# A change to a kernel

A Trainium2 kernel in raw Bass. Each change is traced through the code before it is run; then its result is given, and at the end why.

## The inputs

The reference program's inputs, by name, type and shape:

~~~text
x: float32 [1, 64, 128]
ctx_1024: float32 [1, 6272, 128]
L0_xattn_in_proj_weight: float32 [384, 128]
L0_xattn_in_proj_bias: float32 [384]
L0_xattn_out_proj_weight: float32 [128, 128]
L0_xattn_out_proj_bias: float32 [128]
L0_xattn_lambda_q1: float32 [4]
L0_xattn_lambda_k1: float32 [4]
L0_xattn_lambda_q2: float32 [4]
L0_xattn_lambda_k2: float32 [4]
L0_attn_w_q: float32 [128, 128]
L0_attn_w_k: float32 [128, 128]
L0_attn_w_v: float32 [128, 128]
L0_attn_w_o: float32 [128, 128]
L0_attn_rel_bias_table: float32 [32, 16]
L0_ffn_rw1: float32 [128, 512]
L0_ffn_rb1: float32 [512]
L0_ffn_rw2: float32 [512, 8]
L0_ffn_rb2: float32 [8]
L0_ffn_ew1: float32 [8, 128, 512]
L0_ffn_eb1: float32 [8, 512]
L0_ffn_ew2: float32 [8, 512, 128]
L0_ffn_eb2: float32 [8, 128]
~~~

## The kernel

This version passes the check below. Parts that the changes do not touch are left out, as marked.

~~~python
from contextlib import ExitStack
import numpy as np
import concourse.bass as bass
from concourse import mybir
F32 = mybir.dt.float32
F16 = mybir.dt.float16
U32 = mybir.dt.uint32
ALU = mybir.AluOpType
ACT = mybir.ActivationFunctionType
AX = mybir.AxisListType
P = 128
T = 64
S = 6272
D = 128
H = 16
HD = D // H
SUB = HD // 2
GROUPS = H // 2
GD = 2 * HD
BLK = 32
CHUNKS = 7
CK = S // CHUNKS
HALF = CK // 2
KT = S // P
TPC = KT // CHUNKS
ENTRY_TILES = [2, 2, 2, 1]
ENTRY0 = [0, 2, 4, 6]
EPC = len(ENTRY_TILES)
COLS = 2 * 2 * T
PER_SLOT = EPC * CHUNKS + 1
MROW = EPC * CHUNKS
RING = 3
PROBS = 8
VW = HD + 1
SCALE_IN = 16.0
MSCALE = SCALE_IN * SCALE_IN
EPS = 1e-5
LAMBDA_INIT = 0.8 - 0.6
E = 8
FH = 512
FC = FH // P
LEAD = 6
A_COLS = dict(wq=D, wk=D, ident=P, x=D, bias=3, maskq=4)
B_COLS = dict(wv=D, sel=2 * VW, vb=D, bo=D, lamq=2 * SUB, lamk=2 * SUB, wo=D, awq=D, awk=D, awv=D, awo=D,
              maskk=H // 2, tri=E * E, pair=T, flip=P)
D_COLS = dict(table=H, onehot=2 * T - 1, blk=FC * P, blk8=E * T, rb1=P, eb1=4 * P, parsel=P, eb2=4 * D, ones=P, rb2=E)
def offsets(cols):
    out, at = {}, 0
    for k, n in cols.items():
        out[k] = (at, at + n)
        at += n
    return out, at
A_AT, A_N = offsets(A_COLS)
B_AT, B_N = offsets(B_COLS)
D_AT, D_N = offsets(D_COLS)
def perceiver_layer(nc, a_in, ctx_in, b_in, ew1_in, ew2_in, rw1_in, rw2_in, d_in, bias_scratch, out):
    with ExitStack() as ctx:
        def sb(name, shape, dt=F32):
            return ctx.enter_context(nc.sbuf_tensor(name, shape, dt))
        def sem(name):
            return ctx.enter_context(nc.semaphore(name))
        wa = sb("wa", [P, A_N])
        wb = sb("wb", [P, B_N])
        wd = sb("wd", [32, D_N])
        ctxT = sb("ctxT", [P, S])
        khi = sb("khi", [P, S], F16)
        klo = sb("klo", [P, S], F16)
        kst = sb("kst", [P, 2, S], F16)
        qs = sb("qs", [P, GROUPS, COLS], F16)
        vall = sb("vall", [P, GROUPS, KT, 2 * VW])
        vcur = sb("vcur", [P, 2, KT, 2 * VW])
        probs = sb("probs", [P, PROBS, 2 * COLS])
        accs = sb("accs", [P, GROUPS, COLS])
        ew1 = sb("ew1", [P, E * FH])
        ew2 = ctxT[:, 0:E * FC * D]
        rw1 = sb("rw1", [P, FH])
        rw2 = sb("rw2", [P, FC * E])
        ident16 = sb("ident16", [P, P], F16)
        wk16 = sb("wk16", [P, D])
        bk16 = sb("bk16", [P, 1])
# ... lines 81 to 84 left out
        power = sb("power", [T, 1])
        xn = sb("xn", [T, D])
        xnT = sb("xnT", [P, T])
        qf = sb("qf", [P, T])
        qhi = sb("qhi", [P, T], F16)
        qlo = sb("qlo", [P, T], F16)
        qbd = sb("qbd", [P, 2, 4, T], F16)
        mx = sb("mx", [P, 2, 2, CHUNKS])
        negmax = sb("negmax", [P, 2])
        negmax16 = sb("negmax16", [P, 2, 2], F16)
# ... lines 95 to 140 left out
        y = sb("y", [T, D])
        def a_(k):
            return wa[:, A_AT[k][0]:A_AT[k][1]]
        def b_(k, n=P):
            return wb[0:n, B_AT[k][0]:B_AT[k][1]]
        def d_(k, n):
            return wd[0:n, D_AT[k][0]:D_AT[k][1]]
        ident = a_("ident")
        p1 = ctx.enter_context(nc.psum_tensor("p1", [P, 2, 2, 512], F32))
        ring = ctx.enter_context(nc.psum_tensor("ring", [P, RING, 512], F32))
        acc = ctx.enter_context(nc.psum_tensor("acc", [P, 512], F32))
        a_in_s = sem("a_loaded")
        b_in_s = sem("b_loaded")
        d_in_s = sem("d_loaded")
        ffn_in = sem("ffn_weights_loaded")
        ctx_in_s = [sem(f"ctx_loaded{c}") for c in range(CHUNKS)]
        kst_in = [[sem(f"keys_stacked{p}_{c}") for c in range(CHUNKS)] for p in range(2)]
        q0_in = sem("queries_stacked0")
        q_in = sem("queries_stacked")
        v_in = [sem(f"values_in{p}") for p in range(2)]
        qs_zero = sem("qs_zeroed")
        kst_zero = sem("kst_zeroed")
        kst_set = sem("kst_rows_set")
        ones_set = sem("ones_set")
        ln_s = sem("ln_steps")
        veps_done = sem("variance_with_eps")
        power_set = sem("power_set")
        xn_done = sem("xn_done")
        xnT_ps = sem("xnT_in_psum")
        xnT_done = sem("xnT_done")
        q_ps = sem("q_in_psum")
        id16_done = sem("ident16_done")
        wk_done = sem("wk_scaled")
        qsplit = sem("q_split_steps")
        qbd_done = sem("qbd_done")
        klo_done = sem("klo_done")
        p1_full = sem("pass1_full")
        p1_empty = sem("pass1_reduced")
# ... lines 179 to 233 left out
        def chunk_no(g, c, h):
            return 2 * CHUNKS * g + 2 * c + h
        def entry_no(g, c, e):
            return PER_SLOT * (g + 1) + EPC * c + e
        def products_done(g):
            return PROBS + EPC * CHUNKS * (g + 1)
        def stacked(it, par, ahead_by):
            return (it + (par + ahead_by) // 2 + 1) * 4 * 16
        def bank(i):
            return p1[:, i // 2, i % 2, :] if i < 4 else ring[:, i - 4, :] if i < 7 else acc[:, :]
        po = bank(4)[0:T, 0:2 * H * VW].rearrange("p (h s v) -> p h s v", h=H, s=2)
        pv = bank(4)[0:T, 0:H * VW].rearrange("p (h v) -> p h v", h=H)
        sc = bank(6).rearrange("p (h k) -> p h k", h=H // 2)
        ALL_READ = PER_SLOT * (GROUPS + 1) - 1
        def expert_bias(pe):
            pe.wait_ge(p1_empty, chunk_no(GROUPS, 0, 0))
            for b in range(4):
                pe.matmul(bank(b), d_("eb1", 8)[:, P * b:P * b + P], d_("blk8", 8), start=True, stop=False,
                          skip_group_check=True)
        def tail_pe(pe):
            pe.wait_ge(act_done, ALL_READ)
            for g in range(GROUPS):
                if g in (0, GROUPS - 1):
                    pe.wait_ge(acc_free, GROUPS + (g > 0))
                for h in range(2):
                    for s in range(2):
# ... lines 260 to 267 left out
            pe.wait_ge(attn_done, 1)
            pe.transpose(bank(5)[:, 0:T], attn[:, :], ident[0:T, 0:T]).then_inc(attnT_ps, 1)
            pe.wait_ge(attnT_done, 1)
            pe.matmul(bank(7)[0:T, 0:D], attnT[:, :], b_("wo"), start=True, stop=True).then_inc(proj1_ps, 1)
            pe.wait_ge(xn_done, 2)
            pe.transpose(bank(5)[:, 0:T], xn[:, :], ident[0:T, 0:T]).then_inc(xnT_ps, 1)
            pe.wait_ge(xnT_done, 2)
            pe.matmul(bank(4)[:, 0:T], b_("awq"), x1T[:, 0, :], start=True, stop=True)
            pe.matmul(bank(4)[:, T:2 * T], b_("awk"), x1T[:, 0, :], start=True, stop=True).then_inc(qk_ps, 1)
# ... lines 277 to 339 left out
        def tail_act(act):
            act.wait_ge(vbd_ones, 2)
            act.wait_ge(v_ps, 1)
            for h2 in range(2):
                r = T * h2
                nc.scalar.copy(vbd[r:r + T, :, h2, 0:HD],
                               bank(7)[r:r + T, 0:D].rearrange("p (n h v) -> p n h v", h=2, v=HD)[:, :, h2, :]
                               ).then_inc(vbd_done, 1)
            act.wait_ge(ssub_done, 1)
            nc.scalar.activation(sexp[:, :, :], ssub[:, :, :], ACT.Exp).then_inc(sexp_done, 1)
            act.wait_ge(pT_ps, 1)
            nc.scalar.copy(pT[:, 2:4, :, :].rearrange("p a b t -> p (a b t)"), bank(7)[:, 0:2 * P]).then_inc(pT_done, 1)
            act.wait_ge(hr_ps, 1)
            nc.scalar.activation(hr[:, :, :].rearrange("p f t -> p (f t)"), bank(6), ACT.Relu).then_inc(hr_done, 1)
            for b in range(4):
                act.wait_ge(he_ps, b + 1)
                nc.scalar.activation(hs[:, b, :], bank(b), ACT.Relu).then_inc(hs_done, 1)
                if b == 1:
                    act.wait_ge(gate_s, 3)
                    nc.scalar.activation(lexp[:, :], lsub[:, :], ACT.Exp).then_inc(lexp_done, 1)
        def deviation(pool, n):
            pool.wait_ge(ln_s, 3 * n + 2)
            nc.gpsimd.tensor_scalar(veps[:, :], mv[:, 1:2], EPS, None, ALU.add).then_inc(veps_done, 1)
            pool.wait_ge(veps_done, n + 1)
            nc.gpsimd.tensor_tensor(rstd[:, :], veps[:, :], power[:, :], ALU.pow).then_inc(ln_s, 1)
        def layer_norm(dve, x, n):
            nc.vector.bn_stats(stats[:, :], x).then_inc(ln_s, 1)
            dve.wait_ge(ln_s, 3 * n + 1)
            nc.vector.bn_aggr(mv[:, :], stats[:, :]).then_inc(ln_s, 1)
            dve.wait_ge(ln_s, 3 * n + 3)
            nc.vector.tensor_scalar(xn[:, :], x, mv[:, 0:1], rstd[:, 0:1],
                                    ALU.subtract, ALU.mult).then_inc(xn_done, 1)
        def tail_dve(dve):
# ... lines 373 to 400 left out
            nc.vector.tensor_tensor(ssub[:, :, :], sc, smx[:, :].unsqueeze(2).to_broadcast([P, H // 2, T]),
                                    ALU.subtract).then_inc(ssub_done, 1)
            dve.wait_ge(pT_ps, 1)
            nc.vector.tensor_copy(pT[:, 0:2, :, :].rearrange("p a b t -> p (a b t)"), bank(5)[:, 0:2 * P]).then_inc(pT_done, 1)
# ... lines 405 to 407 left out
            nc.vector.tensor_tensor(attn2[:, :].rearrange("p (h v) -> p h v", h=H), pv[:, :, 0:HD],
                                    rec2[:, :].unsqueeze(2).to_broadcast([T, H, HD]), ALU.mult).then_inc(attn2_done, 1)
            dve.wait_ge(attn2T_ps, 1)
            nc.vector.tensor_copy(attn2T[:, :], bank(5)[:, 0:T]).then_inc(attn2T_done, 1)
            dve.wait_ge(proj2_ps, 1)
            nc.vector.tensor_tensor(x2[:, :], bank(4)[0:T, 0:D], x1[:, :], ALU.add).then_inc(x2_done, 1)
            dve.wait_ge(x2_done, 1)
            layer_norm(dve, x2[:, :], 2)
            dve.wait_ge(xnT_ps, 3)
            nc.vector.tensor_copy(x2T[:, :, :], bank(5)[:, 0:T].unsqueeze(1).to_broadcast([P, 2, T])).then_inc(xnT_done, 1)
            dve.wait_ge(lg_ps, 1)
            nc.vector.tensor_copy(lg[:, :], bank(5)[:, 0:E]).then_inc(gate_s, 1)
            dve.wait_ge(gate_s, 1)
            nc.vector.tensor_reduce(lmx[:, :], lg[:, :], AX.X, ALU.max).then_inc(gate_s, 1)
            dve.wait_ge(gate_s, 2)
            nc.vector.tensor_scalar(lsub[:, :], lg[:, :], lmx[:, 0:1], None, ALU.subtract).then_inc(gate_s, 1)
            other = lg[:, :].unsqueeze(1).to_broadcast([P, E, E])
            own = lg[:, :].unsqueeze(2).to_broadcast([P, E, E])
# ... lines 426 to 428 left out
            nc.vector.tensor_tensor(eqt[:, :, :].rearrange("p a b -> p (a b)"), eq[:, :, :].rearrange("p a b -> p (a b)"),
                                    b_("tri"), ALU.mult).then_inc(gate_s, 1)
            dve.wait_ge(gate_s, 6)
            nc.vector.tensor_tensor(ahead[:, :, :], gt[:, :, :], eqt[:, :, :], ALU.add).then_inc(gate_s, 1)
            dve.wait_ge(gate_s, 7)
            nc.vector.tensor_reduce(rank[:, :], ahead[:, :, :], AX.X, ALU.add).then_inc(gate_s, 1)
            dve.wait_ge(gate_s, 8)
            dve.wait_ge(lexp_done, 1)
            nc.vector.scalar_tensor_tensor(out=sel2[:, :], in0=rank[:, :], scalar=2.0, in1=lexp[:, :],
                                           op0=ALU.is_lt, op1=ALU.mult).then_inc(gate_s, 1)
            dve.wait_ge(gate_s, 9)
            nc.vector.tensor_reduce(den[:, :], sel2[:, :], AX.X, ALU.add).then_inc(gate_s, 1)
            dve.wait_ge(gate_s, 10)
            nc.vector.reciprocal(rden[:, :], den[:, :]).then_inc(gate_s, 1)
            dve.wait_ge(gate_s, 11)
            for e2 in range(2):
                r = T * e2
                nc.vector.tensor_scalar(gate[r:r + T, :], sel2[r:r + T, :].rearrange("p (b a) -> p b a", a=2)[:, :, e2],
                                        rden[r:r + T, 0:1], None, ALU.mult).then_inc(gate_done, 1)
            dve.wait_ge(gate_done, 2)
            dve.wait_ge(eo_ps, 1)
            nc.vector.tensor_tensor(gated[:, :, :], bank(7).rearrange("p (b d) -> p b d", b=4),
                                    gate[:, :].unsqueeze(2).to_broadcast([P, 4, D]), ALU.mult).then_inc(gated_done, 1)
            dve.wait_ge(y_ps, 1)
            nc.vector.tensor_tensor(y[:, :], bank(4)[0:T, 0:D], x2[:, :], ALU.add).then_inc(y_done, 1)
        @block.sync
        def _(sp):
            def stack_keys(g, c, par):
                for b in range(4):
                    src = (khi, khi, klo, klo)[b]
                    sp.dma_start(kst[BLK * b + 1:BLK * b + 1 + GD, par, CK * c:CK * c + CK],
                                 src[GD * g:GD * g + GD, CK * c:CK * c + CK]).then_inc(kst_in[par][c], 16)
            def stack_queries(g, s):
                for b in range(4):
                    sp.dma_start(qs[BLK * b + 1:BLK * b + 1 + GD, g, :],
                                 qbd[GD * g:GD * g + GD, b % 2, :, :].rearrange("p a t -> p (a t)")).then_inc(s, 16)
            sp.dma_start(wa[:, :], a_in).then_inc(a_in_s, 16)
            sp.wait_ge(qs_zero, 1)
            sp.wait_ge(qbd_done, 2)
            stack_queries(0, q0_in)
            sp.wait_ge(kst_set, 2)
            for c in range(CHUNKS):
                sp.wait_ge(klo_done, 2 * c + 2)
                stack_keys(0, c, 0)
                if c == 0:
                    for g in range(1, GROUPS):
                        stack_queries(g, q_in)
            for c in range(CHUNKS):
                stack_keys(1, c, 1)
            sp.wait_ge(act_done, 28)
            for g in range(2):
                sp.dma_start(vcur[:, g, :, :], vall[:, g, :, :]).then_inc(v_in[g], 16)
            sp.wait_ge(rel_sb, 1)
            sp.dma_start(bias_scratch, relT[:, :]).then_inc(rel_out, 16)
            sp.wait_ge(rel_out, 16)
            n = 2 * T - 1
            for half in range(2):
                src = bass.AP(bias_scratch.tensor, bias_scratch.offset + half * (H // 2) * n,
                              [[1, T], [n, H // 2], [1, T]])
                sp.dma_start(relb[T * half:T * half + T, :, :], src).then_inc(rel_in, 16)
            for g in range(GROUPS - 2):
                for c in range(CHUNKS):
                    sp.wait_ge(lg_full, entry_no(g, c, EPC))
                    stack_keys(g + 2, c, g % 2)
                sp.wait_ge(probs_free, products_done(g))
                sp.dma_start(vcur[:, g % 2, :, :], vall[:, g + 2, :, :]).then_inc(v_in[g % 2], 16)
            sp.wait_ge(y_done, 1)
            sp.dma_start(out, y[:, :]).then_inc(out_done, 16)
            sp.wait_ge(out_done, 16)
        @block.gpsimd
        def _(pool):
            nc.gpsimd.memset(power[:, :], -0.5).then_inc(power_set, 1)
            nc.gpsimd.memset(qs[:, :, :].rearrange("p g n -> p (g n)").bitcast(U32), 0).then_inc(qs_zero, 1)
            nc.gpsimd.memset(kst[:, 1, :].bitcast(U32), 0).then_inc(kst_zero, 1)
            pool.wait_ge(kst_zero, 2)
            nc.gpsimd.memset(kst[0:1, 0, :], MSCALE).then_inc(kst_set, 1)
            nc.gpsimd.memset(kst[0:1, 1, :], MSCALE).then_inc(kst_set, 1)
            nc.gpsimd.memset(vall[:, :, :, :].rearrange("p g t v -> p (g t v)"), 1.0).then_inc(ones_set, 1)
            nc.gpsimd.memset(vbd[:, :, :, :].rearrange("p a b v -> p (a b v)"), 0.0).then_inc(vbd_zero, 1)
            pool.wait_ge(vbd_zero, 1)
            for h2 in range(2):
                nc.gpsimd.memset(vbd[T * h2:T * h2 + T, :, h2, HD:VW], 1.0).then_inc(vbd_ones, 1)
            pool.wait_ge(power_set, 1)
            deviation(pool, 0)
            nc.gpsimd.memset(spare[:, :], 0.0).then_inc(probs_free, PROBS)
            for n in (1, 2):
                deviation(pool, n)
        @block.scalar
        def _(act):
            for c in range(CHUNKS):
                act.dma_start(ctxT[:, CK * c:CK * c + CK], ctx_in[:, CK * c:CK * c + CK]).then_inc(ctx_in_s[c], 16)
            act.dma_start(wb[:, :], b_in).then_inc(b_in_s, 16)
            act.dma_start(wd[:, :], d_in).then_inc(d_in_s, 16)
            act.wait_ge(wk_done, 2)
            for u in range(2 * CHUNKS):
                act.wait_ge(lg_full, u + 1)
                nc.scalar.activation(khi[:, HALF * u:HALF * u + HALF], ring[:, u % RING, 0:HALF],
                                     ACT.Identity, bias=bk16[:, :]).then_inc(act_done, 1)
            act.wait_ge(ones_set, 1)
            for c in range(CHUNKS):
                for j, (t0, nt) in enumerate(((0, 4), (4, 3))):
                    i = 2 * CHUNKS + 2 * c + j
                    act.wait_ge(lg_full, i + 1)
                    for t in range(nt):
                        last = nc.scalar.copy(
                            vall[:, :, TPC * c + t0 + t, :].rearrange("p g (h v) -> p g h v", v=VW)[:, :, :, 0:HD],
                            ring[:, i % RING, P * t:P * t + P].rearrange("p (g h v) -> p g h v", g=GROUPS, v=HD))
                    last.then_inc(act_done, 1)
            for dst, src in ((ew1, ew1_in), (ew2, ew2_in), (rw1, rw1_in), (rw2, rw2_in)):
                act.dma_start(dst[:, :], src).then_inc(ffn_in, 16)
            def max_row(g):
                act.wait_ge(lg_full, entry_no(g - 1, CHUNKS, 1))
                nc.scalar.copy(qs[0:1, bass.ds(g, 1), :].rearrange("p g n -> p (g n)"),
                               ring[0:1, MROW % RING, 0:COLS]).then_inc(act_done, 1)
            def slot(g, par, last):
                for c in range(CHUNKS):
                    for e in range(EPC):
                        k = EPC * c + e
                        n = COLS * ENTRY_TILES[e]
                        act.wait_ge(lg_full, entry_no(g, c, e + 1))
                        act.wait_ge(probs_free, EPC * CHUNKS * g + k + 1)
                        nc.scalar.activation(probs[:, (EPC * CHUNKS * par + k) % PROBS, 0:n],
                                             ring[:, k % RING, 0:n], ACT.Exp,
                                             scale=SUB ** -0.5 / MSCALE).then_inc(act_done, 1)
                if not last:
                    max_row(g + 1)
            max_row(0)
            with act.Fori(0, (GROUPS - 2) // 2) as it:
                for par in range(2):
                    slot(2 * it + par, par, False)
            slot(GROUPS - 2, 0, False)
            act.wait_ge(lam_s, 2)
            nc.scalar.activation(lame[:, :], lamd[:, :], ACT.Exp).then_inc(lam_e, 1)
            slot(GROUPS - 1, 1, True)
            tail_act(act)
        @block.vector
        def _(dve):
            nc.vector.memset(kst[:, 0, :].bitcast(U32), 0).then_inc(kst_zero, 1)
            nc.vector.memset(acc[:, 0:COLS], 0.0).then_inc(acc_free, 1)
            dve.wait_ge(a_in_s, 16)
            nc.vector.bn_stats(stats[:, :], a_("x")[0:T, :]).then_inc(ln_s, 1)
            nc.vector.tensor_scalar(wk16[:, :], a_("wk"), SCALE_IN, None, ALU.mult).then_inc(wk_done, 1)
            nc.vector.tensor_scalar(bk16[:, :], a_("bias")[:, 1:2], SCALE_IN, None, ALU.mult).then_inc(wk_done, 1)
            dve.wait_ge(ln_s, 1)
            nc.vector.bn_aggr(mv[:, :], stats[:, :]).then_inc(ln_s, 1)
            nc.vector.tensor_copy(ident16[:, :], ident).then_inc(id16_done, 1)
            dve.wait_ge(ln_s, 3)
            nc.vector.tensor_scalar(xn[:, :], a_("x")[0:T, :], mv[:, 0:1], rstd[:, 0:1],
                                    ALU.subtract, ALU.mult).then_inc(xn_done, 1)
            dve.wait_ge(xnT_ps, 1)
            nc.vector.tensor_copy(xnT[:, :], p1[:, 0, 0, 0:T]).then_inc(xnT_done, 1)
            dve.wait_ge(q_ps, 1)
            nc.vector.tensor_scalar(qf[:, :], p1[:, 0, 1, 0:T], a_("bias")[:, 0:1], SCALE_IN,
                                    ALU.add, ALU.mult).then_inc(qsplit, 1)
            dve.wait_ge(qsplit, 1)
            nc.vector.tensor_copy(qhi[:, :], qf[:, :]).then_inc(qsplit, 1)
            dve.wait_ge(qsplit, 2)
            nc.vector.tensor_tensor(qlo[:, :], qf[:, :], qhi[:, :], ALU.subtract).then_inc(qsplit, 1)
            dve.wait_ge(qsplit, 3)
            for n, part in enumerate((qhi, qlo)):
                nc.vector.tensor_tensor(qbd[:, n, :, :], part[:, :].unsqueeze(1).to_broadcast([P, 4, T]),
                                        a_("maskq").unsqueeze(2).to_broadcast([P, 4, T]),
                                        ALU.mult).then_inc(qbd_done, 1)
            def low_keys(u):
                dve.wait_ge(act_done, u + 1)
                nc.vector.scalar_tensor_tensor(
                    out=klo[:, HALF * u:HALF * u + HALF], in0=ring[:, u % RING, 0:HALF], scalar=bk16[:, 0:1],
                    in1=khi[:, HALF * u:HALF * u + HALF], op0=ALU.add, op1=ALU.subtract).then_inc(klo_done, 1)
            def chunk_max(g, c, h, par):
                dve.wait_ge(p1_full, chunk_no(g, c, h) + 1)
                nc.vector.tensor_reduce(mx[:, par, h, c:c + 1], p1[:, h, :, 0:HALF], AX.XY,
                                        ALU.max).then_inc(p1_empty, 1)
            def group_max(g, par):
                dve.wait_ge(p1_empty, chunk_no(g, CHUNKS, 0))
                nc.vector.tensor_reduce(negmax[:, :], mx[:, par, :, :], AX.X, ALU.max,
                                        negate=True).then_inc(nm_raw, 1)
                dve.wait_ge(nm_raw, g + 1)
                nc.vector.tensor_scalar(negmax16[:, par, :], negmax[:, :], 1.0 / MSCALE, None,
                                        ALU.mult).then_inc(m_ready, 1)
            def save_sums(g):
                dve.wait_ge(probs_free, products_done(g))
                nc.vector.tensor_copy(accs[:, bass.ds(g, 1), :].rearrange("p g n -> p (g n)"),
                                      acc[:, 0:COLS]).then_inc(acc_free, 1)
            for u in range(LEAD):
                low_keys(u)
            for c in range(CHUNKS):
                for h in range(2):
# ... lines 616 to 623 left out
            def lambda_dots():
                dve.wait_ge(b_in_s, 16)
                nc.vector.tensor_tensor(lamp[:, :, :].rearrange("p a b -> p (a b)"), b_("lamq", T), b_("lamk", T),
                                        ALU.mult).then_inc(lam_s, 1)
                dve.wait_ge(lam_s, 1)
                nc.vector.tensor_reduce(lamd[:, :], lamp[:, :, :], AX.X, ALU.add).then_inc(lam_s, 1)
                nc.vector.memset(coef[:, 0:1], 1.0 - LAMBDA_INIT).then_inc(coef_done, 1)
                nc.vector.tensor_tensor(xbo[:, :], a_("x")[0:T, :], b_("bo", T), ALU.add).then_inc(xbo_done, 1)
            def lambda_coefficients():
                dve.wait_ge(lam_e, 1)
                nc.vector.tensor_tensor(lamx[:, :], lame[:, 1:2], lame[:, 0:1], ALU.subtract).then_inc(lam_s, 1)
                dve.wait_ge(lam_s, 3)
                nc.vector.tensor_scalar(coef[:, 1:2], lamx[:, :], -LAMBDA_INIT, 1.0 - LAMBDA_INIT,
                                        ALU.add, ALU.mult).then_inc(coef_done, 1)
                dve.wait_ge(coef_done, 2)
                nc.vector.tensor_scalar(vsc[:, :], coef[:, 1:2], 1.0 - LAMBDA_INIT, None,
                                        ALU.add).then_inc(lam_s, 1)
                dve.wait_ge(lam_s, 4)
                nc.vector.tensor_scalar(vbt[:, :], b_("vb", T), vsc[:, 0:1], None, ALU.mult).then_inc(vbt_done, 1)
            def slot(g, par, last, last_but_one):
                for c in range(CHUNKS):
                    if c < CHUNKS - 1 and not last:
                        for h in range(2):
                            chunk_max(g + 1, c + 1, h, 1 - par)
                    if c == CHUNKS - 1 and not last:
                        group_max(g + 1, 1 - par)
                        if not last_but_one:
                            for h in range(2):
                                chunk_max(g + 2, 0, h, par)
                save_sums(g)
# ... lines 654 to 660 left out
            tail_dve(dve)
        @block.tensor
        def _(pe):
            pe.wait_ge(xn_done, 1)
            pe.transpose(p1[:, 0, 0, 0:T], xn[:, :], ident[0:T, 0:T]).then_inc(xnT_ps, 1)
            pe.wait_ge(xnT_done, 1)
            pe.matmul(p1[:, 0, 1, 0:T], a_("wq"), xnT[:, :], start=True, stop=True).then_inc(q_ps, 1)
            def project_keys(u):
                if u % 2 == 0:
                    pe.wait_ge(ctx_in_s[u // 2], 16)
                if u >= RING:
                    pe.wait_ge(klo_done, u - RING + 1)
                pe.matmul(ring[:, u % RING, 0:HALF], wk16[:, :], ctxT[:, HALF * u:HALF * u + HALF],
                          start=True, stop=True).then_inc(lg_full, 1)
            def project_values(v):
                c, j = divmod(v, 2)
                i = 2 * CHUNKS + v
                if v < RING:
                    pe.wait_ge(klo_done, i - RING + 1)
                else:
                    pe.wait_ge(act_done, i - RING + 1)
                t0, nt = ((0, 4), (4, 3))[j]
                for t in range(nt):
                    k = P * (TPC * c + t0 + t)
                    last = pe.matmul(ring[:, i % RING, P * t:P * t + P], ctxT[:, k:k + P], b_("wv"),
                                     start=True, stop=True)
                last.then_inc(lg_full, 1)
            def pass1(g, c, h, par, arrived):
                if h == 0:
                    pe.wait_ge(kst_in[par][c], arrived)
                if not (isinstance(g, int) and chunk_no(g, c, h) < 2):
                    pe.wait_ge(p1_empty, chunk_no(g, c, h) - 1)
                q = qs[:, bass.ds(g, 1), T * 2 * h:T * 2 * h + 2 * T].rearrange("p g n -> p (g n)")
                for i in range(2):
                    k = CK * c + HALF * i
                    last = pe.matmul(p1[:, h, i, 0:HALF], q, kst[:, par, k:k + HALF], start=True, stop=True)
                last.then_inc(p1_full, 1)
            def pass2(g, c, e, par):
                k = EPC * c + e
                if k >= RING:
                    pe.wait_ge(act_done, entry_no(g, c, e) - RING + 1)
                elif k == 0:
                    pe.wait_ge(act_done, entry_no(g, 0, 0))
                q = qs[:, bass.ds(g, 1), :].rearrange("p g n -> p (g n)")
                for i in range(ENTRY_TILES[e]):
                    t = TPC * c + ENTRY0[e] + i
                    last = pe.matmul(ring[:, k % RING, COLS * i:COLS * i + COLS],
                                     kst[:, par, P * t:P * t + P], q, start=True, stop=True)
                last.then_inc(lg_full, 1)
            def values(g, c, par, it):
                if c == 0:
                    pe.wait_ge(v_in[par], 16 * it + 16)
                    pe.wait_ge(acc_free, g + 1)
                for e in range(EPC):
# ... lines 715 to 723 left out
            def max_row(g, par):
                pe.wait_ge(m_ready, g + 1)
                pe.wait_ge(act_done, entry_no(g - 1, CHUNKS, 0) - RING + 1)
                for h in range(2):
                    last = pe.matmul(ring[0:1, MROW % RING, P * h:P * h + P], negmax16[:, par, h:h + 1],
                                     ident16[:, :], start=True, stop=True)
                last.then_inc(lg_full, 1)
            pe.wait_ge(wk_done, 2)
            for u in range(LEAD):
                project_keys(u)
            pe.wait_ge(qbd_done, 2)
            pe.wait_ge(q0_in, 64)
            v = 0
            for c in range(CHUNKS):
                for h in range(2):
                    pass1(0, c, h, 0, 64)
                    u = 2 * c + h + LEAD
                    if u < 2 * CHUNKS:
                        project_keys(u)
# ... lines 743 to 745 left out
                    for _ in range(3):
                        project_values(v)
                        v += 1
            pe.wait_ge(q_in, 64 * (GROUPS - 1))
            for h in range(2):
                pass1(1, 0, h, 1, 64)
            while v < 2 * CHUNKS:
                project_values(v)
                v += 1
# ... lines 755 to 760 left out
            pe.wait_ge(rel_sb, 1)
            def slot(g, par, it, last, last_but_one):
                for c in range(CHUNKS):
                    for h in range(2):
                        if c < CHUNKS - 1 and not last:
                            pass1(g + 1, c + 1, h, 1 - par, stacked(it, par, 1))
                        pass2(g, c, 2 * h, par)
                        pass2(g, c, 2 * h + 1, par)
                    if c > 0:
                        values(g, c - 1, par, it)
                if not last:
                    max_row(g + 1, 1 - par)
                    if not last_but_one:
                        for h in range(2):
                            pass1(g + 2, 0, h, par, stacked(it, par, 2))
                values(g, CHUNKS - 1, par, it)
# ... lines 777 to 783 left out
def _buckets():
    half, exact, far = 16, 8, 128
    out = []
    for d in range(1 - T, T):
        n = abs(d)
        large = exact + int(np.float32(np.log(np.float32(max(n, 1)) / np.float32(exact)))
                            / np.float32(np.log(far / exact)) * np.float32(half - exact))
        out.append((half if d > 0 else 0) + (n if n < exact else min(large, half - 1)))
    return out
def _pack(cols, total, rows, parts):
    a = np.zeros((rows, total), np.float32)
    for k, v in parts.items():
        a[0:v.shape[0], cols[k][0]:cols[k][1]] = v
    return a
def kernel(**inputs):
# ... lines 799 to 801 left out
    L = "L0_"
    inw, inb = i[L + "xattn_in_proj_weight"].T, i[L + "xattn_in_proj_bias"]
    r = np.arange(P)
    maskq = (r[:, None] % GD // SUB == np.arange(4)[None, :])
    sel = np.zeros((P, 2 * VW), np.float32)
    for j in range(4):
        sel[BLK * j + np.arange(2 * VW), np.arange(2 * VW)] = 1
    maskk = (r[:, None] // HD % (H // 2) == np.arange(H // 2)[None, :])
    tri = np.broadcast_to((np.arange(E)[None, :] < np.arange(E)[:, None]).reshape(1, E * E), (P, E * E))
    onehot = (np.arange(32)[:, None] == np.array(_buckets())[None, :])
    a = _pack(A_AT, A_N, P, dict(wq=inw[:, 0:D], wk=inw[:, D:2 * D], ident=np.eye(P), x=i["x"][0],
                                 bias=inb.reshape(3, D).T, maskq=maskq))
    b = _pack(B_AT, B_N, P, dict(
        wv=inw[:, 2 * D:3 * D], sel=sel, vb=np.broadcast_to(inb[2 * D:], (T, D)),
        bo=np.broadcast_to(i[L + "xattn_out_proj_bias"], (T, D)),
# ... lines 817 to 819 left out
        awv=i[L + "attn_w_v"].T, awo=i[L + "attn_w_o"].T, maskk=maskk, tri=tri, pair=np.tile(np.eye(T), (2, 1)), flip=np.kron(np.eye(2), np.eye(T)[::-1])))
# ... lines 821 to 828 left out
        a_in=a, ctx_in=i["ctx_1024"][0].T, b_in=b,
        ew1_in=i[L + "ffn_ew1"].transpose(1, 0, 2).reshape(P, E * FH),
        ew2_in=i[L + "ffn_ew2"].reshape(E, FC, P, D).transpose(2, 0, 1, 3).reshape(P, E * FC * D),
        rw1_in=i[L + "ffn_rw1"], rw2_in=i[L + "ffn_rw2"].reshape(FC, P, E).transpose(1, 0, 2).reshape(P, FC * E),
        d_in=d)
    arrays = {k: np.ascontiguousarray(v) for k, v in arrays.items()}
    nc = _bacc.Bacc("TRN2", target_bir_lowering=False, num_devices=1)
    args = [nc.dram_tensor(k, v.shape, F32, kind="ExternalInput").ap() for k, v in arrays.items()]
    scratch = nc.dram_tensor("relative_bias", (H, 2 * T - 1), F32, kind="Internal").ap()
    out = nc.dram_tensor("out_dram", (T, D), F32, kind="ExternalOutput").ap()
    perceiver_layer(nc, *args, scratch, out)
    got = _run(nc, [arrays], core_ids=[0])
    return got.results[0]["out_dram"].reshape(1, T, D)
~~~

## The check

Each version is built for the chip and then run in the instruction-level simulator with its race detector on. The run must end, and the outputs must be finite and agree with the reference within bounds. A version can fail by a data race, a semaphore race, a deadlock, NaN or inf, wrong values, a read of memory that it has not written, or a refusal by the build. The simulator fills memory that was never written with NaN and refuses most reads of bytes that still belong to an earlier tile.

## Change 1, to the kernel above

~~~diff
--- before.py
+++ after.py
@@ -18,6 +18,7 @@
 GROUPS = H // 2
 GD = 2 * HD
 BLK = 32
+STK = 4 * GD
 CHUNKS = 7
 CK = S // CHUNKS
 HALF = CK // 2
@@ -40,7 +41,8 @@
 FH = 512
 FC = FH // P
 LEAD = 6
-A_COLS = dict(wq=D, wk=D, ident=P, x=D, bias=3, maskq=4)
+A_COLS = dict(x=D, ident=P, bk=1, bq=GROUPS, maskq=4, wk=D, wq=GROUPS * STK)
+A_FIRST = A_COLS["x"] + A_COLS["ident"] + 1 + GROUPS + 4
 B_COLS = dict(wv=D, sel=2 * VW, vb=D, bo=D, lamq=2 * SUB, lamk=2 * SUB, wo=D, awq=D, awk=D, awv=D, awo=D,
               maskk=H // 2, tri=E * E, pair=T, flip=P)
 D_COLS = dict(table=H, onehot=2 * T - 1, blk=FC * P, blk8=E * T, rb1=P, eb1=4 * P, parsel=P, eb2=4 * D, ones=P, rb2=E)
@@ -53,7 +55,7 @@
 A_AT, A_N = offsets(A_COLS)
 B_AT, B_N = offsets(B_COLS)
 D_AT, D_N = offsets(D_COLS)
-def perceiver_layer(nc, a_in, ctx_in, b_in, ew1_in, ew2_in, rw1_in, rw2_in, d_in, bias_scratch, out):
+def perceiver_layer(nc, a_in, ctx_in, b_in, ew1_in, ew2_in, rw1_in, rw2_in, d_in, bias_scratch, kparts_dram, out):
     with ExitStack() as ctx:
         def sb(name, shape, dt=F32):
             return ctx.enter_context(nc.sbuf_tensor(name, shape, dt))
@@ -63,15 +65,14 @@
         wb = sb("wb", [P, B_N])
         wd = sb("wd", [32, D_N])
         ctxT = sb("ctxT", [P, S])
-        khi = sb("khi", [P, S], F16)
-        klo = sb("klo", [P, S], F16)
+        kparts = sb("kparts", [P, 2, S], F16)
         kst = sb("kst", [P, 2, S], F16)
         qs = sb("qs", [P, GROUPS, COLS], F16)
         vall = sb("vall", [P, GROUPS, KT, 2 * VW])
         vcur = sb("vcur", [P, 2, KT, 2 * VW])
         probs = sb("probs", [P, PROBS, 2 * COLS])
         accs = sb("accs", [P, GROUPS, COLS])
-        ew1 = sb("ew1", [P, E * FH])
+        ew1 = kparts[:, :, :].rearrange("p a n -> p (a n)").bitcast(F32)[:, 0:E * FH]
         ew2 = ctxT[:, 0:E * FC * D]
         rw1 = sb("rw1", [P, FH])
         rw2 = sb("rw2", [P, FC * E])
@@ -85,10 +86,9 @@
         power = sb("power", [T, 1])
         xn = sb("xn", [T, D])
         xnT = sb("xnT", [P, T])
-        qf = sb("qf", [P, T])
-        qhi = sb("qhi", [P, T], F16)
-        qlo = sb("qlo", [P, T], F16)
-        qbd = sb("qbd", [P, 2, 4, T], F16)
+        bq16 = sb("bq16", [STK, GROUPS])
+        qf = sb("qf", [STK, GROUPS, T])
+        qparts = sb("qparts", [STK, GROUPS, T], F16)
         mx = sb("mx", [P, 2, 2, CHUNKS])
         negmax = sb("negmax", [P, 2])
         negmax16 = sb("negmax16", [P, 2, 2], F16)
@@ -155,12 +155,13 @@
         ffn_in = sem("ffn_weights_loaded")
         ctx_in_s = [sem(f"ctx_loaded{c}") for c in range(CHUNKS)]
         kst_in = [[sem(f"keys_stacked{p}_{c}") for c in range(CHUNKS)] for p in range(2)]
-        q0_in = sem("queries_stacked0")
-        q_in = sem("queries_stacked")
+        k_out = [sem(f"keys_spread{c}") for c in range(CHUNKS)]
+        wk_in = sem("wk_loaded")
+        wq_in = sem("wq_loaded")
         v_in = [sem(f"values_in{p}") for p in range(2)]
         qs_zero = sem("qs_zeroed")
         kst_zero = sem("kst_zeroed")
-        kst_set = sem("kst_rows_set")
+        kst_set = sem("kst_row_set")
         ones_set = sem("ones_set")
         ln_s = sem("ln_steps")
         veps_done = sem("variance_with_eps")
@@ -171,8 +172,10 @@
         q_ps = sem("q_in_psum")
         id16_done = sem("ident16_done")
         wk_done = sem("wk_scaled")
+        q_read = sem("q_out_of_psum")
         qsplit = sem("q_split_steps")
-        qbd_done = sem("qbd_done")
+        q0_done = sem("queries0_done")
+        q_done = sem("queries_done")
         klo_done = sem("klo_done")
         p1_full = sem("pass1_full")
         p1_empty = sem("pass1_reduced")
@@ -238,7 +241,7 @@
         def products_done(g):
             return PROBS + EPC * CHUNKS * (g + 1)
         def stacked(it, par, ahead_by):
-            return (it + (par + ahead_by) // 2 + 1) * 4 * 16
+            return (it + (par + ahead_by) // 2 + 1) * 16
         def bank(i):
             return p1[:, i // 2, i % 2, :] if i < 4 else ring[:, i - 4, :] if i < 7 else acc[:, :]
         po = bank(4)[0:T, 0:2 * H * VW].rearrange("p (h s v) -> p h s v", h=H, s=2)
@@ -453,26 +456,20 @@
             nc.vector.tensor_tensor(y[:, :], bank(4)[0:T, 0:D], x2[:, :], ALU.add).then_inc(y_done, 1)
         @block.sync
         def _(sp):
+            def spread_keys(c):
+                sp.dma_start(kparts_dram[:, :, CK * c:CK * c + CK],
+                             kparts[:, :, CK * c:CK * c + CK]).then_inc(k_out[c], 16)
             def stack_keys(g, c, par):
-                for b in range(4):
-                    src = (khi, khi, klo, klo)[b]
-                    sp.dma_start(kst[BLK * b + 1:BLK * b + 1 + GD, par, CK * c:CK * c + CK],
-                                 src[GD * g:GD * g + GD, CK * c:CK * c + CK]).then_inc(kst_in[par][c], 16)
-            def stack_queries(g, s):
-                for b in range(4):
-                    sp.dma_start(qs[BLK * b + 1:BLK * b + 1 + GD, g, :],
-                                 qbd[GD * g:GD * g + GD, b % 2, :, :].rearrange("p a t -> p (a t)")).then_inc(s, 16)
-            sp.dma_start(wa[:, :], a_in).then_inc(a_in_s, 16)
-            sp.wait_ge(qs_zero, 1)
-            sp.wait_ge(qbd_done, 2)
-            stack_queries(0, q0_in)
-            sp.wait_ge(kst_set, 2)
+                k = kparts_dram[GD * g:GD * g + GD, :, CK * c:CK * c + CK]
+                src = bass.AP(k.tensor, k.offset, [[0, 2], [S, 2 * GD], [1, CK]])
+                sp.dma_start(kst[0:STK, par, CK * c:CK * c + CK], src).then_inc(kst_in[par][c], 16)
+            for s0, s1, s in ((0, A_FIRST, a_in_s), (A_FIRST, A_FIRST + D, wk_in), (A_FIRST + D, A_N, wq_in)):
+                sp.dma_start(wa[:, s0:s1], a_in[:, s0:s1]).then_inc(s, 16)
             for c in range(CHUNKS):
                 sp.wait_ge(klo_done, 2 * c + 2)
+                spread_keys(c)
+                sp.wait_ge(k_out[c], 16)
                 stack_keys(0, c, 0)
-                if c == 0:
-                    for g in range(1, GROUPS):
-                        stack_queries(g, q_in)
             for c in range(CHUNKS):
                 stack_keys(1, c, 1)
             sp.wait_ge(act_done, 28)
@@ -498,18 +495,24 @@
         @block.gpsimd
         def _(pool):
             nc.gpsimd.memset(power[:, :], -0.5).then_inc(power_set, 1)
-            nc.gpsimd.memset(qs[:, :, :].rearrange("p g n -> p (g n)").bitcast(U32), 0).then_inc(qs_zero, 1)
-            nc.gpsimd.memset(kst[:, 1, :].bitcast(U32), 0).then_inc(kst_zero, 1)
+            nc.gpsimd.memset(qs[STK:P, :, :].rearrange("p g n -> p (g n)").bitcast(U32), 0).then_inc(qs_zero, 1)
+            pool.wait_ge(power_set, 1)
+            deviation(pool, 0)
+            nc.gpsimd.memset(kst[STK:P, 1, :].bitcast(U32), 0).then_inc(kst_zero, 1)
             pool.wait_ge(kst_zero, 2)
-            nc.gpsimd.memset(kst[0:1, 0, :], MSCALE).then_inc(kst_set, 1)
-            nc.gpsimd.memset(kst[0:1, 1, :], MSCALE).then_inc(kst_set, 1)
+            for n in range(2):
+                nc.gpsimd.memset(kst[STK:STK + 1, n, :], MSCALE).then_inc(kst_set, 1)
+            pool.wait_ge(qsplit, 3)
+            nc.gpsimd.tensor_tensor(
+                qs[0:STK, 1:GROUPS, :].rearrange("p g (a t) -> p g a t", a=4),
+                qparts[:, 1:GROUPS, :].unsqueeze(2).to_broadcast([STK, GROUPS - 1, 4, T]),
+                a_("maskq")[0:STK, :].unsqueeze(1).unsqueeze(3).to_broadcast([STK, GROUPS - 1, 4, T]),
+                ALU.mult).then_inc(q_done, 1)
             nc.gpsimd.memset(vall[:, :, :, :].rearrange("p g t v -> p (g t v)"), 1.0).then_inc(ones_set, 1)
             nc.gpsimd.memset(vbd[:, :, :, :].rearrange("p a b v -> p (a b v)"), 0.0).then_inc(vbd_zero, 1)
             pool.wait_ge(vbd_zero, 1)
             for h2 in range(2):
                 nc.gpsimd.memset(vbd[T * h2:T * h2 + T, :, h2, HD:VW], 1.0).then_inc(vbd_ones, 1)
-            pool.wait_ge(power_set, 1)
-            deviation(pool, 0)
             nc.gpsimd.memset(spare[:, :], 0.0).then_inc(probs_free, PROBS)
             for n in (1, 2):
                 deviation(pool, n)
@@ -522,7 +525,7 @@
             act.wait_ge(wk_done, 2)
             for u in range(2 * CHUNKS):
                 act.wait_ge(lg_full, u + 1)
-                nc.scalar.activation(khi[:, HALF * u:HALF * u + HALF], ring[:, u % RING, 0:HALF],
+                nc.scalar.activation(kparts[:, 0, HALF * u:HALF * u + HALF], ring[:, u % RING, 0:HALF],
                                      ACT.Identity, bias=bk16[:, :]).then_inc(act_done, 1)
             act.wait_ge(ones_set, 1)
             for c in range(CHUNKS):
@@ -534,11 +537,13 @@
                             vall[:, :, TPC * c + t0 + t, :].rearrange("p g (h v) -> p g h v", v=VW)[:, :, :, 0:HD],
                             ring[:, i % RING, P * t:P * t + P].rearrange("p (g h v) -> p g h v", g=GROUPS, v=HD))
                     last.then_inc(act_done, 1)
+            for c in range(CHUNKS):
+                act.wait_ge(k_out[c], 16)
             for dst, src in ((ew1, ew1_in), (ew2, ew2_in), (rw1, rw1_in), (rw2, rw2_in)):
                 act.dma_start(dst[:, :], src).then_inc(ffn_in, 16)
             def max_row(g):
                 act.wait_ge(lg_full, entry_no(g - 1, CHUNKS, 1))
-                nc.scalar.copy(qs[0:1, bass.ds(g, 1), :].rearrange("p g n -> p (g n)"),
+                nc.scalar.copy(qs[STK:STK + 1, bass.ds(g, 1), :].rearrange("p g n -> p (g n)"),
                                ring[0:1, MROW % RING, 0:COLS]).then_inc(act_done, 1)
             def slot(g, par, last):
                 for c in range(CHUNKS):
@@ -552,6 +557,7 @@
                                              scale=SUB ** -0.5 / MSCALE).then_inc(act_done, 1)
                 if not last:
                     max_row(g + 1)
+            act.wait_ge(q_done, 1)
             max_row(0)
             with act.Fori(0, (GROUPS - 2) // 2) as it:
                 for par in range(2):
@@ -563,37 +569,43 @@
             tail_act(act)
         @block.vector
         def _(dve):
-            nc.vector.memset(kst[:, 0, :].bitcast(U32), 0).then_inc(kst_zero, 1)
+            nc.vector.memset(kst[STK:P, 0, :].bitcast(U32), 0).then_inc(kst_zero, 1)
             nc.vector.memset(acc[:, 0:COLS], 0.0).then_inc(acc_free, 1)
             dve.wait_ge(a_in_s, 16)
             nc.vector.bn_stats(stats[:, :], a_("x")[0:T, :]).then_inc(ln_s, 1)
-            nc.vector.tensor_scalar(wk16[:, :], a_("wk"), SCALE_IN, None, ALU.mult).then_inc(wk_done, 1)
-            nc.vector.tensor_scalar(bk16[:, :], a_("bias")[:, 1:2], SCALE_IN, None, ALU.mult).then_inc(wk_done, 1)
+            nc.vector.tensor_scalar(bk16[:, :], a_("bk"), SCALE_IN, None, ALU.mult).then_inc(wk_done, 1)
             dve.wait_ge(ln_s, 1)
             nc.vector.bn_aggr(mv[:, :], stats[:, :]).then_inc(ln_s, 1)
+            dve.wait_ge(wk_in, 16)
+            nc.vector.tensor_scalar(wk16[:, :], a_("wk"), SCALE_IN, None, ALU.mult).then_inc(wk_done, 1)
+            nc.vector.tensor_scalar(bq16[:, :], a_("bq")[0:STK, :], SCALE_IN, None, ALU.mult).then_inc(qsplit, 1)
             nc.vector.tensor_copy(ident16[:, :], ident).then_inc(id16_done, 1)
             dve.wait_ge(ln_s, 3)
             nc.vector.tensor_scalar(xn[:, :], a_("x")[0:T, :], mv[:, 0:1], rstd[:, 0:1],
                                     ALU.subtract, ALU.mult).then_inc(xn_done, 1)
-            dve.wait_ge(xnT_ps, 1)
-            nc.vector.tensor_copy(xnT[:, :], p1[:, 0, 0, 0:T]).then_inc(xnT_done, 1)
-            dve.wait_ge(q_ps, 1)
-            nc.vector.tensor_scalar(qf[:, :], p1[:, 0, 1, 0:T], a_("bias")[:, 0:1], SCALE_IN,
-                                    ALU.add, ALU.mult).then_inc(qsplit, 1)
-            dve.wait_ge(qsplit, 1)
-            nc.vector.tensor_copy(qhi[:, :], qf[:, :]).then_inc(qsplit, 1)
-            dve.wait_ge(qsplit, 2)
-            nc.vector.tensor_tensor(qlo[:, :], qf[:, :], qhi[:, :], ALU.subtract).then_inc(qsplit, 1)
-            dve.wait_ge(qsplit, 3)
-            for n, part in enumerate((qhi, qlo)):
-                nc.vector.tensor_tensor(qbd[:, n, :, :], part[:, :].unsqueeze(1).to_broadcast([P, 4, T]),
-                                        a_("maskq").unsqueeze(2).to_broadcast([P, 4, T]),
-                                        ALU.mult).then_inc(qbd_done, 1)
+            def queries():
+                half = slice(STK // 2, STK)
+                dve.wait_ge(q_ps, 1)
+                dve.wait_ge(qsplit, 1)
+                nc.vector.scalar_tensor_tensor(
+                    out=qf[:, :, :], in0=p1[0:STK, 0, 1, :].rearrange("p (g t) -> p g t", g=GROUPS), scalar=SCALE_IN,
+                    in1=bq16[:, :].unsqueeze(2).to_broadcast([STK, GROUPS, T]),
+                    op0=ALU.mult, op1=ALU.add).then_inc(q_read, 1)
+                dve.wait_ge(q_read, 1)
+                nc.vector.tensor_copy(qparts[:, :, :], qf[:, :, :]).then_inc(qsplit, 1)
+                dve.wait_ge(qsplit, 2)
+                nc.vector.tensor_tensor(qparts[half, :, :], qf[half, :, :], qparts[half, :, :],
+                                        ALU.subtract).then_inc(qsplit, 1)
+                dve.wait_ge(qsplit, 3)
+                nc.vector.tensor_tensor(
+                    qs[0:STK, 0, :].rearrange("p (a t) -> p a t", a=4),
+                    qparts[:, 0, :].unsqueeze(1).to_broadcast([STK, 4, T]),
+                    a_("maskq")[0:STK, :].unsqueeze(2).to_broadcast([STK, 4, T]), ALU.mult).then_inc(q0_done, 1)
             def low_keys(u):
                 dve.wait_ge(act_done, u + 1)
                 nc.vector.scalar_tensor_tensor(
-                    out=klo[:, HALF * u:HALF * u + HALF], in0=ring[:, u % RING, 0:HALF], scalar=bk16[:, 0:1],
-                    in1=khi[:, HALF * u:HALF * u + HALF], op0=ALU.add, op1=ALU.subtract).then_inc(klo_done, 1)
+                    out=kparts[:, 1, HALF * u:HALF * u + HALF], in0=ring[:, u % RING, 0:HALF], scalar=bk16[:, 0:1],
+                    in1=kparts[:, 0, HALF * u:HALF * u + HALF], op0=ALU.add, op1=ALU.subtract).then_inc(klo_done, 1)
             def chunk_max(g, c, h, par):
                 dve.wait_ge(p1_full, chunk_no(g, c, h) + 1)
                 nc.vector.tensor_reduce(mx[:, par, h, c:c + 1], p1[:, h, :, 0:HALF], AX.XY,
@@ -609,7 +621,14 @@
                 dve.wait_ge(probs_free, products_done(g))
                 nc.vector.tensor_copy(accs[:, bass.ds(g, 1), :].rearrange("p g n -> p (g n)"),
                                       acc[:, 0:COLS]).then_inc(acc_free, 1)
-            for u in range(LEAD):
+            for u in range(2):
+                low_keys(u)
+            dve.wait_ge(xnT_ps, 1)
+            nc.vector.tensor_copy(xnT[:, :], p1[:, 0, 0, 0:T]).then_inc(xnT_done, 1)
+            for u in range(2, 4):
+                low_keys(u)
+            queries()
+            for u in range(4, LEAD):
                 low_keys(u)
             for c in range(CHUNKS):
                 for h in range(2):
@@ -661,10 +680,6 @@
             tail_dve(dve)
         @block.tensor
         def _(pe):
-            pe.wait_ge(xn_done, 1)
-            pe.transpose(p1[:, 0, 0, 0:T], xn[:, :], ident[0:T, 0:T]).then_inc(xnT_ps, 1)
-            pe.wait_ge(xnT_done, 1)
-            pe.matmul(p1[:, 0, 1, 0:T], a_("wq"), xnT[:, :], start=True, stop=True).then_inc(q_ps, 1)
             def project_keys(u):
                 if u % 2 == 0:
                     pe.wait_ge(ctx_in_s[u // 2], 16)
@@ -729,14 +744,26 @@
                                      ident16[:, :], start=True, stop=True)
                 last.then_inc(lg_full, 1)
             pe.wait_ge(wk_done, 2)
-            for u in range(LEAD):
+            for u in range(3):
                 project_keys(u)
-            pe.wait_ge(qbd_done, 2)
-            pe.wait_ge(q0_in, 64)
+            pe.wait_ge(xn_done, 1)
+            pe.transpose(p1[:, 0, 0, 0:T], xn[:, :], ident[0:T, 0:T]).then_inc(xnT_ps, 1)
+            project_keys(3)
+            pe.wait_ge(wq_in, 16)
+            pe.wait_ge(xnT_done, 1)
+            for g in range(GROUPS):
+                last = pe.matmul(p1[0:STK, 0, 1, T * g:T * g + T], a_("wq")[:, STK * g:STK * g + STK], xnT[:, :],
+                                 start=True, stop=True)
+            last.then_inc(q_ps, 1)
+            for u in range(4, LEAD):
+                project_keys(u)
+            pe.wait_ge(q0_done, 1)
+            pe.wait_ge(qs_zero, 1)
+            pe.wait_ge(kst_set, 2)
             v = 0
             for c in range(CHUNKS):
                 for h in range(2):
-                    pass1(0, c, h, 0, 64)
+                    pass1(0, c, h, 0, 16)
                     u = 2 * c + h + LEAD
                     if u < 2 * CHUNKS:
                         project_keys(u)
@@ -746,9 +773,9 @@
                     for _ in range(3):
                         project_values(v)
                         v += 1
-            pe.wait_ge(q_in, 64 * (GROUPS - 1))
+            pe.wait_ge(q_done, 1)
             for h in range(2):
-                pass1(1, 0, h, 1, 64)
+                pass1(1, 0, h, 1, 16)
             while v < 2 * CHUNKS:
                 project_values(v)
                 v += 1
@@ -802,15 +829,17 @@
     L = "L0_"
     inw, inb = i[L + "xattn_in_proj_weight"].T, i[L + "xattn_in_proj_bias"]
     r = np.arange(P)
-    maskq = (r[:, None] % GD // SUB == np.arange(4)[None, :])
+    row = np.arange(STK) % (2 * GD) // 2
+    maskq = (row[:, None] // SUB == np.arange(4)[None, :])
+    dims = GD * np.arange(GROUPS)[:, None] + row[None, :]
     sel = np.zeros((P, 2 * VW), np.float32)
     for j in range(4):
         sel[BLK * j + np.arange(2 * VW), np.arange(2 * VW)] = 1
     maskk = (r[:, None] // HD % (H // 2) == np.arange(H // 2)[None, :])
     tri = np.broadcast_to((np.arange(E)[None, :] < np.arange(E)[:, None]).reshape(1, E * E), (P, E * E))
     onehot = (np.arange(32)[:, None] == np.array(_buckets())[None, :])
-    a = _pack(A_AT, A_N, P, dict(wq=inw[:, 0:D], wk=inw[:, D:2 * D], ident=np.eye(P), x=i["x"][0],
-                                 bias=inb.reshape(3, D).T, maskq=maskq))
+    a = _pack(A_AT, A_N, P, dict(x=i["x"][0], ident=np.eye(P), bk=inb[D:2 * D, None], bq=inb[0:D][dims.T],
+                                 maskq=maskq, wk=inw[:, D:2 * D], wq=inw[:, 0:D][:, dims.ravel()]))
     b = _pack(B_AT, B_N, P, dict(
         wv=inw[:, 2 * D:3 * D], sel=sel, vb=np.broadcast_to(inb[2 * D:], (T, D)),
         bo=np.broadcast_to(i[L + "xattn_out_proj_bias"], (T, D)),
@@ -835,7 +864,8 @@
     nc = _bacc.Bacc("TRN2", target_bir_lowering=False, num_devices=1)
     args = [nc.dram_tensor(k, v.shape, F32, kind="ExternalInput").ap() for k, v in arrays.items()]
     scratch = nc.dram_tensor("relative_bias", (H, 2 * T - 1), F32, kind="Internal").ap()
+    kparts = nc.dram_tensor("key_parts", (D, 2, S), F16, kind="Internal").ap()
     out = nc.dram_tensor("out_dram", (T, D), F32, kind="ExternalOutput").ap()
-    perceiver_layer(nc, *args, scratch, out)
+    perceiver_layer(nc, *args, scratch, kparts, out)
     got = _run(nc, [arrays], core_ids=[0])
     return got.results[0]["out_dram"].reshape(1, T, D)
~~~

### Trace

1. Hunks in order.
- `STK = 64`; `A_COLS` reordered, `A_FIRST` = 128+128+1+8+4 = 269, wk 269:397, wq 397:909.
- New DRAM `kparts_dram` (128, 2, 6272) F16.
- `khi`/`klo` become `kparts`; `ew1` aliases `kparts`.
- `bq16` [64,8], `qf` and `qparts` [64,8,64].
- New semaphores `k_out[c]`, `wk_in`, `wq_in`, `q_read`, `q0_done`, `q_done`; `q0_in`, `q_in`, `qbd_done` go.
- `stacked` drops the factor 4.
- SP: `spread_keys`, one-DMA `stack_keys`, three loads of `wa`.
- Pool: memsets on partitions 64:128, `deviation(0)` earlier, product into `qs[0:64, 1:8]`.
- ACT: writes `kparts[:,0]`, waits `k_out`, max row to partition 64, waits `q_done`.
- DVE: `queries()`, `low_keys` into `kparts[:,1]`, new order.
- PE: transpose and 8 query matmuls into `p1[0:64,0,1]` among key projections; `pass1` counts 16.
- Host: `row`, `maskq`, `dims`, permuted `wq`, `bq`.

2. Layout of `kst`. The source is `[[0,2],[S,32],[1,CK]]` at row 16g of a (128,2,S) tensor. Stepping S gives flat row j = 2·dim + part, so partition p holds dim (p%32)//2, hi for even p and lo for odd p, repeated for 32:64. For g=7 the flat rows are 224..255 of 256, in bounds. The Trainium skill, "DMA: Bandwidth & Descriptors", allows a repeated source; the leading dim of 2 limits the engines used, and the full 16 still marks completion.

3. Layout of `qs`. `row = arange(64) % 32 // 2` matches step 2. `wq` column 64g+p is query dim 16g+row[p], and `bq[p,g]` = `inb[dims.T]`. `qparts` holds hi on all 64 partitions; partitions 32:64 then become `qf - hi`. The contraction gives qhi·(khi+klo) + qlo·(khi+klo), the four terms of the old blocks. `(ps·16) + 16·bq` equals the old `(ps+bq)·16`. `row // 4` gives mask column 0..3, as `r % 16 // 4` did. Partition 64 pairs MSCALE with the max row; 65:128 are zero on both sides.

4. Query matmuls. Each writes 64 columns of bank 1, 8 × 64 = 512, each with `start=True, stop=True`. The Trainium skill, "PSUM — Partial Sum Buffer", states that `first_mm` clears bits and not data, so earlier groups' columns survive. Does DVE read bank 1 while PE writes? It waits `q_ps` ≥ 1, raised by the last matmul, and matmuls complete in program order. `pass1(0,0,0)` overwrites banks 0 and 1 after `q0_done`, which DVE raises after waiting `q_read` and `qsplit` 3; the `xnT` copy out of bank 0 completed before PE passed `xnT_done`.

5. Counts. `qsplit`: `bq16` 1, copy 2, subtract 3, each waited in turn on DVE, and Pool waits 3. `wk_done`: `bk16` and `wk16`, 2; `wk16` reads wk after `wk_in`. `ln_s`: `bn_stats` 1, `bn_aggr` 2, Pool `rstd` 3. `kst_zero` 2 (DVE, Pool) precedes the MSCALE rows; `kst_set` 2. PE reads `wq` after `wq_in`, and `ident` after `xn_done`, which follows DVE's `a_in_s` wait. Pool reads `maskq` after `qsplit` 3, same chain.

6. Deadlock at start? PE projects u=0,1,2 (lg_full 3), ACT writes hi, DVE runs `low_keys` 0,1 after raising `xn_done`. `xn_done` needs `ln_s` 3 from Pool, whose `deviation(0)` waits `ln_s` 2 and then its own `veps_done`. PE transposes; `project_keys(3)` needs `klo_done` 1, met. DVE copies `xnT`, runs `low_keys` 2,3 (act_done 3,4), then `queries()` with `q_ps`. PE u=4,5 need `klo_done` 2,3, met. `pass1(0,0)` needs `kst_in[0][0]` 16, from SP after `klo_done` 2 and `k_out[0]`. ACT's `ones_set` follows Pool's product, which needs only `qsplit` 3. No cycle appears.

7. PSUM ring. `project_keys(3)` writes ring slot 0 after `klo_done` ≥ 1, i.e. after DVE's read, which waited on ACT's read through `act_done`. The transpose goes to bank 0, a different bank from the ring's 4..6. DVE and ACT never read one ring slot together, given `dve.wait_ge(act_done, u + 1)`.

8. `stacked` values. Each chunk semaphore now gains 16 per stack. `pass1(g+1, c+1, 1-par)` with par=0, it=0 waits 16 on `kst_in[1]`: group 1. With par=1, it=0: (0+1+1)·16 = 32 on `kst_in[0]`: group 2, the second stack there. `pass1(g+2, 0, par)`, it=0, par=0: 32. For g=5 (it=2, par=1), ahead 2: (2+1+1)·16 = 64 on `kst_in[1][0]`: groups 1,3,5,7. A later stack is issued only after `lg_full` shows the earlier group's `pass2` done, so two DMAs never share one of these semaphores in flight.

9. DRAM round trip. `spread_keys(c)` reads `kparts` columns of chunk c after `klo_done` ≥ 2c+2; each `klo` write waited for the matching hi write. `sp.wait_ge(k_out[c], 16)` precedes every `stack_keys` reading that chunk, for all groups. The removed `sp.wait_ge(kst_set, 2)` ordered DMAs behind the memsets; these now touch 64:128 and the DMAs 0:64, disjoint. PE carries `kst_set` and `qs_zero` itself. Partitions 0:64 of `kst` and `qs` are written in full before their first reads (`kst_in`, `q0_done`, `q_done`).

10. `ew1` alias. `kparts` is 2·6272·2 = 25088 bytes; `ew1` takes 4096·4 = 16384. Does the load overwrite live keys? ACT waits all `k_out[c]` ≥ 16. Each spread followed `klo_done` 2c+2, so ACT's writes, DVE's reads and writes and the spreads are all complete. Later stacks read DRAM only. SBUF shrinks by the separate `ew1`.

11. Max row. ACT writes `qs[64:65, g]` from PSUM partition 0. It must follow Pool's zero memset and `pass1`'s reads. `lg_full` comes from PE, which waited `qs_zero`, and whose `max_row` waits `m_ready`, after all `pass1` reductions of that group. `act.wait_ge(q_done, 1)` adds Pool's product, which lies on partitions 0:64 anyway. Input start 0 and output start 64 are both quadrant starts with one partition, each taken from dim 0; whether ScalarE accepts differing starts, the Trainium skill does not say.

12. Operand legality. `scalar_tensor_tensor` in `queries` has one PSUM input, one SBUF input and an immediate. The subtract has both inputs and output starting at 32; per the Trainium skill, "VectorE: DVE Perf Modes", equal start partitions satisfy the compiler check. Its in-place output is element for element. Pool's product uses only SBUF, with three free dims (7,4,64), within a 4-D pattern, both inputs starting at 0, F16 × F32 into F16. Pool and DVE read `qparts` and write different groups of `qs`. Pool's `rstd` reads `power` after `power_set`.

13. Lines 616-623, 743-745, 755-760 and 777-783 are left out; any count there on `kst_in` or the removed semaphores cannot be checked.

14. Weighing. No printed wait is unmet, no count is ambiguous and the layouts agree. The riskiest new access is the `ew1` load over `kparts`, closed by `act.wait_ge(k_out[c], 16)`; next is the DRAM re-read, closed by `sp.wait_ge(k_out[c], 16)`. The residual risk is a build refusal of the partition-shifted copy, the stride-0 DMA or Pool's broadcast product. The forecast is a pass.

Verdict before the run: it passes the check (chance of passing: 72 in 100).

### Result

The version failed with a data race.

~~~text
RaceCondition: Serialization hazard (Pool instruction with Q7 core 0 writing SBUF partitions 64-79 then Pool instruction with Q7 core 4 writing SBUF partitions 64-79): the earlier instruction is Pool instruction #12 and engine Pool is only synchronized with Pool instructions through #10 when the current instruction issues; two Q7 cores both reading, or both writing, the same 16 SBUF partitions at the same time can corrupt data and hang the Pool engine (seen on trn2 hardware). Make the Pool engine wait for the earlier instruction's completion before it issues the current one.
Earlier instruction:
I-209 :  PL Memset out=[dt.float16@kst_set+809088:[[12544, 1], [1, 6272]]] mode=Const constant=23552  update:S[kst_row_set]++1
Current instruction:
I-212 :  PL Memset out=[dt.float32@vall_set:[[7056, 128], [1, 7056]]] mode=Const constant=1065353216  update:S[ones_set]++1
~~~

## Trying a fix

I-209, Pool instruction #12, is the `kst_set` memset for n=1: 809088 = 64 × 12544 + 6272, so it writes partition 64. Cores count from the operand's start, hence core 0 serves it. I-212 is the `vall` memset from partition 0, whose core 4 serves 64-79. In between, Pool waits only for `qsplit`, raised by DVE; its synchronization stops at #10. Moving the row from `kst[0:1]` to `kst[STK:STK + 1]` set this off. Pool must wait for both row memsets before `vall`; there the product need not wait. The move of `deviation(pool, 0)` opened a likely twin: its `veps_done` wait separated the `vbd_ones` memset starting at 64 from the `spare` memset. The allocation of `spare` is not printed; `vbd_ones` 2 restores the separation.

~~~diff
--- before.py
+++ after.py
@@ -509,4 +509,5 @@
                 a_("maskq")[0:STK, :].unsqueeze(1).unsqueeze(3).to_broadcast([STK, GROUPS - 1, 4, T]),
                 ALU.mult).then_inc(q_done, 1)
+            pool.wait_ge(kst_set, 2)
             nc.gpsimd.memset(vall[:, :, :, :].rearrange("p g t v -> p (g t v)"), 1.0).then_inc(ones_set, 1)
             nc.gpsimd.memset(vbd[:, :, :, :].rearrange("p a b v -> p (a b v)"), 0.0).then_inc(vbd_zero, 1)
@@ -514,4 +515,5 @@
             for h2 in range(2):
                 nc.gpsimd.memset(vbd[T * h2:T * h2 + T, :, h2, HD:VW], 1.0).then_inc(vbd_ones, 1)
+            pool.wait_ge(vbd_ones, 2)
             nc.gpsimd.memset(spare[:, :], 0.0).then_inc(probs_free, PROBS)
             for n in (1, 2):
~~~

`kst_set` reaches 2 only when both row memsets have completed, so core 0 has left partitions 64-79 before core 4 starts `vall`. `vbd_ones` 2 does the same before `spare`. Both counts come solely from earlier Pool instructions, so neither wait closes a cycle or alters a count, and no memory is added. The run stopped early, so a fault in the DRAM round trip or in left-out lines may still be hidden; a pass is the likelier outcome. Chance of passing: 82 in 100.

The patched version passed the check.

The run confirms that the `kst_set` wait cures the fault the message names; the patched version was not run on a chip. No run tested the `vbd_ones` wait alone, and it rests on a guess at the left-out allocation of `spare`, so it may be more order than needed. The patch gives up any overlap of `vall` and `spare` with the memsets waited for; the change itself stays whole.

## Why change 1 failed

The rule comes from the message: two Q7 cores must not both read, or both write, the same 16 partitions at once, whatever tensor the bytes belong to. Program order on Pool does not hold one core back for another, as the Trainium skill, "GPSIMD Engine Reference", states. Before the change the row memsets started at partition 0, as `vall` does, so core 0 served partitions 0-15 in both instructions. The message reports corruption and hangs on trn2.

The trace in hindsight. No step walked the Pool queue instruction by instruction. Step 1 noted "memsets on partitions 64:128", and step 5 recorded "`kst_zero` 2 (DVE, Pool) precedes the MSCALE rows; `kst_set` 2". That checked what comes before the rows and not what follows them on Pool. Step 9 said "PE carries `kst_set` and `qs_zero` itself", which looks only to the readers of those bytes and leaves out Pool instructions on other tensors.

The gap was visible in the printed code. The large memsets of `qs` and `kst` that start at partition 64 are followed by Pool waits on its own later or same increments (`veps_done`, `kst_zero`). The two row memsets had no such wait before `vall` in the failing version.

The counts in steps 2, 8 and 10 recount correctly. Step 14 was false in limiting the residual risk to a build refusal and in forecasting a pass: it left out the missing order on Pool. The build refusals that it feared did not occur: the patched version keeps those lines.

To carry over. When a change moves the start partition of an operand of a GpSimd compute instruction, list the GpSimd compute instructions before and after it that read, or write, the same 16-partition group as it does from another start partition, in any tensor. Check that in each pair GpSimd, before it issues the later instruction, either executes an explicit drain or waits for the completion of the earlier one: on its semaphore, on that of a GpSimd compute instruction after it, or on another engine's increment that is itself ordered after that completion.
